# A change to a kernel

A Trainium2 kernel in raw Bass. Each change is traced through the code before it is run; then its result is given, and at the end why.

## The inputs

From the reference program:

~~~python
kernel_name = 'mk_adaln_ffn_d1_seqx_r2_2e9d1d'
~~~

The reference program's inputs, by name, type and shape:

~~~text
x: float32 [8, 512, 2048]
itok_B_0_23: int32 [8]
L0_cond_W: float32 [2048, 2048]
L0_cond_b: float32 [2048]
L0_cond_lora_As: float32 [32, 2048, 16]
L0_cond_lora_Bs: float32 [32, 16, 2048]
L0_ffn_route_w: float32 [8, 2048]
L0_ffn_A: float32 [8, 16, 2048]
L0_ffn_Bw: float32 [8, 2048, 16]
~~~

## The kernel

This version passes the check below. Lines that stand in the diff are not repeated here, as marked.

~~~python
from contextlib import ExitStack
import concourse.bass as bass
from concourse import mybir
ALU = mybir.AluOpType
ACT = mybir.ActivationFunctionType
AX_X = mybir.AxisListType.X
F32 = mybir.dt.float32
F32R = mybir.dt.float32r
I32 = mybir.dt.int32
P = 128
GROUP = 32
NGROUPS = P // GROUP
def adaln_ffn(nc, xT, slot_of, W, PT, bias, loraA, loraB, BwT, outT):
    NB, NQ, _, PC, T = xT.shape
    C = NQ * PC
    NP2 = C // 2
    NWB, NWH, _, WO, WI = W.shape
    E = 8
    R = 16
    ER = E * R
# ... lines 21 to 29 stand in the diff
    SRING = 4
    NWP = NWB * NWH
    PT_PARTS = [(0, 2), (2, 4), (4, 8), (8, 12), (12, 16)]
    NPT = len(PT_PARTS)
    OPEN = NWB // 2
    ORDER = [(blk, part) for part in range(NWH) for blk in range(OPEN)] + [
        (blk, part) for blk in range(OPEN, NWB) for part in range(NWH)]
    DONE = [max(n for n in range(NWP) if ORDER[n][0] == blk) + 1 for blk in range(NWB)]
    NPIECES = NB * NQ
    assert ER == P and WI == 2 * P and NWB == NP2 and NB * R == P and BIAS_ROW < GROUP
    ctx = ExitStack()
    with ctx:
        def sb(name, shape, dt=F32, scope=ctx):
            return scope.enter_context(nc.sbuf_tensor(name, shape, dt))
        def psum(name, shape):
            return ctx.enter_context(nc.psum_tensor(name, shape, F32))
        def sem(name):
            return ctx.enter_context(nc.semaphore(name))
        phase1 = ExitStack()
        w_ring = sb("w_ring", [P, WRING, WO, WI], F32, phase1)
        phase1.close()
        x_hi = sb("x_hi", [P, SRING, 2, T], F32R)
        x_lo = sb("x_lo", [P, SRING, 2, T], F32R)
        assert WRING == 2 * SRING and WO * WI == 2 * T
# ... lines 54 to 78 stand in the diff
        m_lo = sb("m_lo", [P, C, ER], F32R)
        ext = [sb(f"ext{i}", [P, C, GROUP]) for i in range(2)]
# ... lines 81 to 107 stand in the diff
        d_w = [sem(f"d_w{i}") for i in range(WRING)]
# ... lines 109 to 122 stand in the diff
        def x_landed(eng, k):
            eng.wait_ge(d_x[k % XRING], 16 * (k // XRING + 1))
        def x_pair(u, j):
# ... lines 126 to 138 stand in the diff
            if blk == 3:
                return [(bank_r, 6, 1), (bank_l, 7, 1)]
            return [(bank_out[blk % 2], 2 * blk, 2)]
        M_LOTS = [sum(len(w_banks(b)) for b in range(blk + 1)) for blk in range(NWB)]
        def out_banks(u, j):
            nt = UNITS[u][2]
            if nt == T:
                return bank_out[j % 2][:, :, :]
            return bank_out[j // 2 % 2][:, j % 2, :].rearrange("p (i t) -> p i t", i=2)
        def pairs_added(u, j):
            if UNITS[u][2] == T:
                return NP2 * u + j - 1
            if UNITS[u - 1][2] == T and j < 4:
                return NP2 * u - 1 + j // 2
            return NP2 * u + j - 3
        block = ctx.enter_context(nc.Block())
        @block.sync
        def _(sp):
            def load_w(n):
                if n >= WRING:
                    sp.wait_ge(t_w, n - WRING + 1)
                blk, part = ORDER[n]
                if n == 0:
                    sp.dma_start(w_ring[:, 0, 0:WO // 2, :], W[blk, part, :, 0:WO // 2, :]).then_inc(d_w_first, 16)
                    sp.dma_start(w_ring[:, 0, WO // 2:WO, :], W[blk, part, :, WO // 2:WO, :]).then_inc(d_w[0], 16)
                else:
                    sp.dma_start(w_ring[:, n % WRING, :, :], W[blk, part]).then_inc(d_w[n % WRING], 16)
            def load_x(k):
                slot = k % XRING
# ... lines 168 to 174 stand in the diff
                sp.wait_ge(v_out, (k + 1) * (PC // 2))
                sp.dma_start(outT[k // NQ, k % NQ], x_ring[:, k % XRING, :, :]).then_inc(d_out[k % XRING], 16)
            for n in range(NWP):
                load_w(n)
                if n in (1, 3, 5):
                    k = 2 + n // 2
                    c0, c1 = PT_PARTS[k]
                    sp.dma_start(pt[:, c0:c1, :], PT[:, c0:c1, :]).then_inc(d_pt[k], 16)
                if n == 7:
                    sp.dma_start(bias_sb[:, :], bias).then_inc(d_bias, 16)
                if n == BW_AT:
                    sp.dma_start(bw_raw, BwT).then_inc(d_bw, 16)
                if n >= NWP - 4 * NQ and n % 4 == 3:
                    load_x((n - NWP + 4 * NQ) // 4)
            for k in range(NQ, XRING):
                load_x(k)
            LAG = 2
            LAST = NPIECES - NQ
            for k in range(LAST):
                store(k)
                if k >= LAG and k - LAG + XRING < NPIECES:
                    load_x(k - LAG + XRING)
            for u in range(NB - 1, NU):
                b, t0, nt = UNITS[u]
                for j in range(NP2):
                    sp.wait_ge(v_out, NP2 * u + j + 1)
                    q, c = 2 * j // PC, 2 * j % PC
                    sp.dma_start(outT[b, q, :, c:c + 2, t0:t0 + nt], x_pair(u, j)).then_inc(d_last, 16)
            for s in range(XRING):
                sp.wait_ge(d_out[s], 16 * len(range(s, LAST, XRING)))
# ... lines 205 to 230 stand in the diff
                if u == 2:
                    pool.wait_ge(d_la, 16 * (NB - 2))
# ... lines 233 to 254 stand in the diff
                c0, c1 = PT_PARTS[k]
                act.dma_start(pt[:, c0:c1, :], PT[:, c0:c1, :]).then_inc(d_pt[k], 16)
            act.dma_start(slots[:, :], slot_of).then_inc(d_slots, 16)
            act.wait_ge(d_slots, 16)
            slot = [act.value_load(slots[0:1, b:b + 1], min_val=0, max_val=NSLOTS - 1) for b in range(NB)]
            def load_a(b0, b1):
                for b in range(b0, b1):
                    act.dma_start(la[:, b, :, :].rearrange("p c r -> p (c r)"),
                                  loraA[bass.ds(slot[b], 1), :, :].rearrange("s p n -> p (s n)")).then_inc(
                                      d_la0 if b < 2 else d_la, 16)
            def copy(out, in_, done):
                act.activation(out, in_, ACT.Copy).then_inc(done, 1)
            def m_block(n):
                act.wait_ge(t_w, DONE[n])
                for bank, c, k in w_banks(n):
                    sums = bank[:, :, 0:PN] if k == 2 else bank[:, 0:PN].unsqueeze(1)
                    copy(m_hi[:, c:c + k, :], sums[:, :, E:PN], a_m)
# ... lines 272 to 292 stand in the diff
                m_block(n)
            def split_hi(u, j):
                b, _, nt = UNITS[u]
                g = NP2 * u + j
                if u == 0 and j < SRING:
                    act.wait_ge(t_w, NWP - WRING + j + 1)
                elif g >= SRING:
                    act.wait_ge(t_main, g - SRING + 1)
                x_landed(act, NQ * b + 2 * j // PC)
                copy(x_hi[:, g % SRING, :, 0:nt], x_pair(u, j), a_xhi)
            for j in range(SRING):
# ... lines 304 to 336 stand in the diff
                dve.tensor_tensor(out, a, b, ALU.subtract).then_inc(done, 1)
            def m_block(n):
                for i, (bank, c, k) in enumerate(w_banks(n)):
                    sums = bank[:, :, 0:PN] if k == 2 else bank[:, 0:PN].unsqueeze(1)
                    dve.wait_ge(a_m, 3 * (M_LOTS[n] - len(w_banks(n)) + i + 1))
                    sub(m_lo[:, c:c + k, :], sums[:, :, E:PN], m_hi[:, c:c + k, :], v_m)
            dve.memset(warm[:, :], 0.0).then_inc(v_warm, 1)
            dve.wait_ge(d_bias, 16)
            for c in range(C):
                for k in range(NPT):
                    if c == PT_PARTS[k][0]:
                        dve.wait_ge(d_pt[k], 16)
                if c == 0:
                    dve.tensor_scalar(pb_sum[0][:, :], pt[:, 0, :], bias_sb[:, 0:1], None, ALU.mult).then_inc(v_pb, 1)
                else:
                    dve.wait_ge(v_pb, c)
# ... lines 353 to 371 stand in the diff
                m_block(n)
            def split_lo(u, j):
                nt = UNITS[u][2]
                g = NP2 * u + j
                if u == 0 and j < SRING:
                    dve.wait_ge(t_w, NWP - SRING + j + 1)
                elif g >= SRING:
# ... lines 379 to 430 stand in the diff
                dve.tensor_tensor(x, out_banks(u, j), x, ALU.add).then_inc(v_out, 1)
            dve.wait_ge(g_const, CONSTS)
            for j in range(SRING):
# ... lines 434 to 449 stand in the diff
                weigh_lo(u)
                if u >= 1:
                    for j in range(NP2 - HELD[u] + 1, NP2):
                        add_x(u - 1, j)
            for j in range(NP2):
                add_x(NU - 1, j)
        @block.tensor
        def _(pe):
            mm = pe.matmul
            def w_piece(n):
                blk, part = ORDER[n]
                if part == 0 and blk >= OPEN:
                    pe.wait_ge(v_m, M_LOTS[blk - OPEN if blk < OPEN + 2 else blk - 2])
                halves = ((0, WO // 2), (WO // 2, WO)) if n == 0 else ((0, WO),)
                for o0, o1 in halves:
                    if o1 == WO:
                        pe.wait_ge(d_w[n % WRING], 16 * (n // WRING + 1))
                    else:
                        pe.wait_ge(d_w_first, 16)
                    for i in range(2):
                        bank = w_banks(blk)[i][0][:, 0:PN] if len(w_banks(blk)) == 2 else w_banks(blk)[0][0][:, i, 0:PN]
                        for o in range(o0, o1):
                            k = part * WO + o
                            for p in range(NPT):
                                if blk == 0 and i == 0 and k == PT_PARTS[p][0]:
                                    pe.wait_ge(d_pt[p], 16)
                            last = mm(bank, w_ring[:, n % WRING, o, i * P:(i + 1) * P],
                                      pt[:, k, :], start=(k == 0), stop=(k == C - 1))
                last.then_inc(t_w, 1)
            pe.wait_ge(v_warm, 1)
            for _ in range(WARM_UP):
                mm(bank_h[:, :], warm[:, 0:P], warm[:, :], start=True, stop=True)
            for n in range(BP_AT):
                w_piece(n)
            pe.wait_ge(g_lb, 1)
            pe.wait_ge(v_m, M_LOTS[OPEN - 1])
            for c in range(C):
                last = mm(bank_l[:, 0:PN], lb_cols[:, c, :, :].rearrange("p b r -> p (b r)"), pt[:, c, :],
                          start=(c == 0), stop=(c == C - 1))
# ... lines 489 to 505 stand in the diff
                if u == 0 and j < 2:
                    pe.wait_ge(v_m, M_LOTS[-1])
                else:
                    pe.wait_ge(v_out, pairs_added(u, j))
                if u == 0 and j == 0:
                    pe.wait_ge(v_bw, 1)
                if j == 0:
                    pe.wait_ge(v_whlo, u + 1)
                hi, lo = wh_hi[u % 2][:, 0:nt], wh_lo[u % 2][:, 0:nt]
                for i in range(2):
                    o = slice((2 * j + i) * P, (2 * j + i + 1) * P)
                    out = out_banks(u, j)[:, i, :]
                    mm(out, bw_hi[:, o], hi, start=True, stop=False)
# ... lines 519 to 529 stand in the diff
                        if c % PC == 0:
                            x_landed(pe, NQ * b + c // PC)
                        if u == 0 and c % 2 == 0:
                            pe.wait_ge(a_m, 3 * M_LOTS[c // 2])
                        last = mm(bank_e[g * GROUP:(g + 1) * GROUP, 0:nt], ext[u % 2][:, c, :], x_pair(u, c // 2)[:, c % 2, :],
# ... lines 535 to 541 stand in the diff
                for j in range(NP2):
                    g = NP2 * u + j
                    pe.wait_ge(v_xlo, g + 1)
                    for i in range(2):
                        c = 2 * j + i
                        hi, lo = x_hi[:, g % SRING, i, 0:nt], x_lo[:, g % SRING, i, 0:nt]
                        mm(h, m_hi[:, c, :], hi, start=(c == 0), stop=False)
                        mm(h, m_hi[:, c, :], lo, start=False, stop=False)
                        last = mm(h, m_lo[:, c, :], hi, start=False, stop=(c == C - 1))
                    last.then_inc(t_main, 1)
                    if j == LOG_AT:
# ... lines 553 to 569 stand in the diff
            for j in range(NP2):
                out_pair(NU - 1, j)
def kernel(x, itok_B_0_23, L0_cond_W, L0_cond_b, L0_cond_lora_As, L0_cond_lora_Bs, L0_ffn_route_w, L0_ffn_A, L0_ffn_Bw):
    import numpy as np
    import concourse.bacc as bacc
    from concourse.bass_utils import run_bass_kernel_spmd
    x, slot_of, W, bias, loraA, loraB, route_w, A, Bw = (np.asarray(a) for a in (
        x, itok_B_0_23, L0_cond_W, L0_cond_b, L0_cond_lora_As, L0_cond_lora_Bs, L0_ffn_route_w, L0_ffn_A, L0_ffn_Bw))
    nb, t, d = x.shape
    dout, din = W.shape
    nslots, _, r = loraA.shape
    e = route_w.shape[0]
    c, pc, wblock, wo = d // P, 4, 2 * P, 4
    arrays = {
        "xT": x.reshape(nb, t, c // pc, pc, P).transpose(0, 2, 4, 3, 1),
        "slot_of": slot_of.reshape(1, nb),
        "W": W.reshape(dout // (wo * P), wo, P, din // wblock, wblock).transpose(3, 0, 2, 1, 4),
        "PT": np.concatenate([route_w, A.reshape(e * r, dout)]).reshape(e * r + e, dout // P, P).transpose(2, 1, 0),
        "bias": bias.reshape(dout // P, P).T,
        "loraA": loraA.reshape(nslots, c, P, r).transpose(0, 2, 1, 3).reshape(nslots, P, c * r),
        "loraB": loraB.reshape(nslots, r, dout // P, P).transpose(0, 3, 2, 1).reshape(nslots, P, dout // P * r),
        "BwT": Bw.transpose(0, 2, 1).reshape(e * r, dout),
    }
    arrays = {name: np.ascontiguousarray(a) for name, a in arrays.items()}
    nc = bacc.Bacc("TRN2", target_bir_lowering=False, num_devices=1)
    ins = [nc.dram_tensor(name, a.shape, mybir.dt.from_np(a.dtype), kind="ExternalInput").ap() for name, a in arrays.items()]
    outT = nc.dram_tensor("outT", arrays["xT"].shape, F32, kind="ExternalOutput").ap()
    adaln_ffn(nc, *ins, outT)
    got = run_bass_kernel_spmd(nc, [arrays], core_ids=[0]).results[0]["outT"]
    return np.ascontiguousarray(got.transpose(0, 4, 1, 3, 2).reshape(nb, t, d))
~~~

## The check

Each version is built for the chip and then run in the instruction-level simulator with its race detector on. The run must end, and the outputs must be finite and agree with the reference within bounds. A version can fail by a data race, a semaphore race, a deadlock, NaN or inf, wrong values, a read of memory that it has not written, or a refusal by the build. The simulator fills memory that was never written with NaN and refuses most reads of bytes that still belong to an earlier tile.

## Change 1, to the kernel above

~~~diff
--- before.py
+++ after.py
@@ -21,9 +21,7 @@
     PN = ER + E
     SCALING = 32 / R
     NSLOTS = loraA.shape[0]
-    TQ = T // P
     BIAS_ROW = E + R
-    BLK = T // GROUP
     STACK = 3 * GROUP
     XRING = 12
     WRING = 8
@@ -54,25 +52,25 @@
         x_ring = sb("x_ring", [P, XRING, PC, T])
         lb = x_ring[:, 8, :, :].rearrange("p c t -> p (c t)").rearrange("p (b c r) -> p b c r", b=NB, c=C)
         bw_raw = x_ring[:, 9, :, :].rearrange("p c t -> p (c t)")
-        place = x_ring[:, 10, 0:2, :].rearrange("p c t -> p (c t)").rearrange("p (b g j) -> p b g j", b=NB, g=NGROUPS)
         lb_cols = x_ring[:, 11, :, :].rearrange("p c t -> p (c t)").rearrange("p (c b r) -> p c b r", b=NB, c=C)
-        EARLY = range(8, 12)
+        EARLY = (8, 9, 11)
         phase1 = ExitStack()
         pt = sb("pt", [P, C, PN], F32, phase1)
-        g_a = sb("g_a", [P, NB, PN], F32, phase1)
+        g_a = sb("g_a", [GROUP, NB, PN], F32, phase1)
         bp = sb("bp", [P, PN], F32, phase1)
-        gz = sb("gz", [P, PN], F32, phase1)
+        pb = sb("pb", [1, PN], F32, phase1)
         warm = sb("warm", [P, T], mybir.dt.bfloat16, phase1)
-        z_route = sb("z_route", [P, PN], F32, phase1)
-        to_bias_row = sb("to_bias_row", [P, NGROUPS, GROUP], F32, phase1)
-        spread0 = sb("spread0", [P, E, R], F32, phase1)
+        ones = sb("ones", [P, 1], F32, phase1)
+        beats0 = sb("beats0", [P, E, R], F32, phase1)
         phase1.close()
-        e_part = sb("e_part", [GROUP, NGROUPS, T])
-        logt = sb("logt", [GROUP, BLK, GROUP])
+        e_top = sb("e_top", [2 * GROUP, T])
+        e_two = sb("e_two", [2 * GROUP, T])
+        e_odd = sb("e_odd", [GROUP, T])
+        e_sum = sb("e_sum", [GROUP, T])
         wh_hi = [sb(f"wh_hi{i}", [P, T], F32R) for i in range(2)]
         wh_lo = [sb(f"wh_lo{i}", [P, T], F32R) for i in range(2)]
-        h_sb = sb("h_sb", [P, T])
-        assert C * PN + NB * PN + 3 * PN + 2 * P + T // 2 <= 10 * T, "the second lot covers the first"
+        wh = sb("wh", [P, T])
+        assert C * PN + NB * PN + 2 * PN + P + 1 + T // 2 <= 9 * T, "the second lot covers the first"
         pb_sum = [sb(f"pb_sum{i}", [P, PN]) for i in range(2)]
         bias_sb = sb("bias_sb", [P, C])
         m_hi = sb("m_hi", [P, C, ER], F32R)
@@ -81,27 +79,22 @@
         la = sb("la", [P, NB, C, R])
         bw_hi = sb("bw_hi", [P, C * P], F32R)
         bw_lo = sb("bw_lo", [P, C * P], F32R)
-        g_st = sb("g_st", [P, NB, PN], F32R)
-        e_bias = sb("e_bias", [GROUP, 1])
+        g_st = sb("g_st", [STACK, NB, 3, ER], F32R)
+        g_h, g_own, g_rival = g_a[:, :, E:PN], g_a[:, :, 0:E].unsqueeze(3).broadcast_to([GROUP, NB, E, R]), (
+            g_a[:, :, 0:E].unsqueeze(2).broadcast_to([GROUP, NB, R, E]))
+        G_PARTS = ((0, g_h, lambda ap: ap), (1, g_own, lambda ap: ap.rearrange("p b (e r) -> p b e r", e=E)),
+                   (2, g_rival, lambda ap: ap.rearrange("p b (r e) -> p b r e", e=E)))
+        e_bias = sb("e_bias", [2 * GROUP, 1])
         e_st = sb("e_st", [STACK, T], F32R)
         slots = sb("slots", [1, NB], I32)
-        prefer = sb("prefer", [GROUP, E])
-        top = sb("top", [GROUP, BLK])
-        top_split = sb("top_split", [GROUP, BLK, 2], F32R)
-        is_top = sb("is_top", [GROUP, BLK, E])
-        score = sb("score", [GROUP, BLK, E])
-        best = sb("best", [GROUP, BLK])
-        one_hot = sb("one_hot", [GROUP, BLK, E])
-        spread = sb("spread", [P, ER], F32R)
-        w_tok = sb("w_tok", [GROUP, BLK, GROUP])
-        w_rows = sb("w_rows", [GROUP, T])
-        w_er = sb("w_er", [P, T], F32R)
+        beats = sb("beats", [P, ER], F32R)
+        all_beaten = sb("all_beaten", [P, 1])
+        ahead = sb("ahead", [P, T], F32R)
         bank_e = psum("bank_e", [P, T])
         bank_h = psum("bank_h", [P, T])
         bank_r = psum("bank_r", [P, T])
         bank_l = psum("bank_l", [P, T])
         bank_out = [psum(f"bank_out{i}", [P, 2, T]) for i in range(2)]
-        g_banks = [(bank_e, 0, 3), (bank_h, 3, 6), (bank_r, 6, NB)]
         d_slots, d_bias, d_bw, d_lb, d_la0, d_la = (sem(n) for n in ("d_slots", "d_bias", "d_bw", "d_lb", "d_la0", "d_la"))
         d_pt = [sem(f"d_pt{i}") for i in range(NPT)]
         d_w_first = sem("d_w_first")
@@ -109,14 +102,15 @@
         d_x = [sem(f"d_x{i}") for i in range(XRING)]
         d_out = [sem(f"d_out{i}") for i in range(XRING)]
         d_last = sem("d_last")
+        d_g = sem("d_g")
         g_zero, g_const, g_lb, g_ext = sem("g_zero"), sem("g_const"), sem("g_lb"), sem("g_ext")
-        g_sum = sem("g_sum")
-        t_pb, t_bp, t_g, t_w = (sem(n) for n in ("t_pb", "t_bp", "t_g", "t_w"))
-        t_ext, t_main, t_log, t_stack, t_route, t_out = (sem(n) for n in ("t_ext", "t_main", "t_log", "t_stack", "t_route", "t_out"))
-        a_spread, a_bp, a_ghi, a_bw, a_m = (sem(n) for n in ("a_spread", "a_bp", "a_ghi", "a_bw", "a_m"))
-        a_xhi, a_e, a_ehi, a_w, a_h, a_wh = (sem(n) for n in ("a_xhi", "a_e", "a_ehi", "a_w", "a_h", "a_wh"))
-        v_warm, v_pb, v_gz, v_g, v_glo, v_elo, v_bw, v_m, v_xlo, v_top, v_route, v_wh, v_whlo, v_out = (
-            sem(n) for n in ("v_warm", "v_pb", "v_gz", "v_g", "v_glo", "v_elo", "v_bw", "v_m", "v_xlo", "v_top", "v_route", "v_wh", "v_whlo", "v_out"))
+        t_pb, t_bp, t_w = (sem(n) for n in ("t_pb", "t_bp", "t_w"))
+        t_ext, t_main, t_log, t_rival, t_stack, t_count, t_out = (
+            sem(n) for n in ("t_ext", "t_main", "t_log", "t_rival", "t_stack", "t_count", "t_out"))
+        a_beats, a_bp, a_ghi, a_bw, a_m = (sem(n) for n in ("a_beats", "a_bp", "a_ghi", "a_bw", "a_m"))
+        a_xhi, a_top, a_odd, a_ehi, a_log, a_wh = (sem(n) for n in ("a_xhi", "a_top", "a_odd", "a_ehi", "a_log", "a_wh"))
+        v_warm, v_pb, v_glo, v_bw, v_m, v_xlo, v_two, v_sum, v_elo, v_ahead, v_w, v_wh, v_whlo, v_out = (
+            sem(n) for n in ("v_warm", "v_pb", "v_glo", "v_bw", "v_m", "v_xlo", "v_two", "v_sum", "v_elo", "v_ahead", "v_w", "v_wh", "v_whlo", "v_out"))
         UNITS = [(b, 0, T) for b in range(NB - 1)] + [(NB - 1, t, T // 2) for t in (0, T // 2)]
         NU = len(UNITS)
         HELD = [2] * (NU - 1) + [3]
@@ -126,13 +120,12 @@
             b, t0, nt = UNITS[u]
             k = NQ * b + 2 * j // PC
             return x_ring[:, k % XRING, 2 * j % PC:2 * j % PC + 2, t0:t0 + nt]
-        CONSTS = E + 1 + 1 + NGROUPS + 1 + 2
         WARM_UP = 6
         BW_AT = 19
-        BP_AT, G_AT = 20, 24
-        EHI_AT, ELO_AT, LOG_AT, W_AT = 5, 1, 4, 3
-        SUMS = 3
-        TOPS = 9
+        BP_AT = 20
+        TWO_AT, ODD_AT, SUM_AT, EHI_AT, ELO_AT = 0, 0, 1, 1, 2
+        LOG_AT, AHEAD_AT, COUNT_AT, W_AT = 4, 5, 6, 7
+        CONSTS = 1 + (2 + E - 1) + 1 + (E - 1) + 1
         def w_banks(blk):
             if blk == 2:
                 return [(bank_e, 4, 1), (bank_h, 5, 1)]
@@ -168,7 +161,7 @@
                 if k >= XRING:
                     sp.wait_ge(d_out[slot], 16 * (k // XRING))
                 elif slot in EARLY:
-                    sp.wait_ge(t_g, len(g_banks))
+                    sp.wait_ge(t_bp, 1)
                     sp.wait_ge(v_bw, 1)
                 sp.dma_start(x_ring[:, slot, :, :], xT[k // NQ, k % NQ]).then_inc(d_x[slot], 16)
             def store(k):
@@ -205,26 +198,28 @@
             sp.wait_ge(d_last, 16 * NP2 * (NU - NB + 1))
         @block.gpsimd
         def _(pool):
-            zeroed = (place, to_bias_row[:, :, :], z_route[:, :], e_bias[:, :], spread0[:, :, :], w_tok[:, :, :], w_er[:, :].bitcast(F32),
-                      ext[0][:, :, :], ext[1][:, :, :])
+            zeroed = (e_bias[:, :], g_a[:, :, :], ext[0][:, :, :], ext[1][:, :, :])
             for t in zeroed:
                 pool.memset(t, 0.0).then_inc(g_zero, 1)
-            for e in range(E):
-                pool.memset(prefer[:, e:e + 1], float(E - e)).then_inc(g_const, 1)
-            pool.wait_ge(g_zero, len(zeroed))
-            pool.memset(to_bias_row[:, :, BIAS_ROW:BIAS_ROW + 1], 1.0).then_inc(g_const, 1)
-            def where_zero(ap, value, base, pattern):
-                pool.affine_select(out=ap, in_=ap, compare_op=ALU.not_equal, fill=value, base=base,
-                                   pattern=pattern, channel_multiplier=1).then_inc(g_const, 1)
-            where_zero(place[:, :, :, E:E + R], SCALING, 0, [[-R, NB], [0, NGROUPS], [-1, R]])
-            where_zero(e_bias[:, :], 1.0, -BIAS_ROW, [[0, 1]])
-            for g in range(NGROUPS):
-                if g:
-                    pool.wait_ge(g_const, E + 3 + g)
-                where_zero(z_route[:, 0:E], 1.0, -GROUP * g, [[-1, E]])
-            where_zero(spread0[:, :, :], 1.0, 0, [[-1, E], [0, R]])
-            pool.wait_ge(g_const, CONSTS - 1)
-            where_zero(spread0[:, :, :], 1.0, -E, [[-1, E], [0, R]])
+            pool.memset(ones[:, :], 1.0).then_inc(g_const, 1)
+            pool.memset(beats0[:, :, :], 1.0).then_inc(g_zero, 1)
+            pool.memset(all_beaten[:, :], -0.5).then_inc(g_zero, 1)
+            pool.wait_ge(g_zero, len(zeroed) + 2)
+            def select(ap, keep, value, base, pattern, channel=1):
+                pool.affine_select(out=ap, in_=ap, compare_op=keep, fill=value, base=base,
+                                   pattern=pattern, channel_multiplier=channel).then_inc(g_const, 1)
+            select(e_bias[:, :], ALU.not_equal, 1.0, -BIAS_ROW, [[0, 1]])
+            select(g_a[:, :, 0:E], ALU.not_equal, 1.0, 0, [[0, NB], [-1, E]])
+            select(beats0[:, :, :], ALU.is_ge, 0.0, 0, [[-R, E], [0, R]])
+            pool.wait_ge(g_const, 4)
+            select(beats0[:, :, :], ALU.is_ge, 0.0, -1, [[R + 1, E], [0, R]], -1)
+            for e in range(1, E):
+                pool.wait_ge(g_const, 4 + e)
+                select(beats0[:, 0:e, :], ALU.not_equal, -1.0, -R * e, [[-1, e], [0, R]])
+            for e in range(1, E):
+                if e >= 2:
+                    pool.wait_ge(g_const, 4 + E + e - 2)
+                select(all_beaten[:, :], ALU.is_ge, e - 0.5, R * e - 1, [[0, 1]], -1)
             pool.wait_ge(d_lb, 16 * NB)
             pool.tensor_copy(lb_cols, lb.rearrange("p b c r -> p c b r")).then_inc(g_lb, 1)
             def load_ext(u):
@@ -233,22 +228,9 @@
                 if u >= 2:
                     pool.wait_ge(t_ext, u - 1)
                 pool.tensor_copy(ext[u % 2][:, :, E:E + R], la[:, UNITS[u][0], :, :]).then_inc(g_ext, 1)
-            def add_groups(u):
-                nt = UNITS[u][2]
-                part = e_part[:, :, 0:nt]
-                pool.wait_ge(a_e, NGROUPS * u + 2)
-                pool.tensor_tensor(part[:, 0, :], part[:, 0, :], part[:, 1, :], ALU.add).then_inc(g_sum, 1)
-                pool.wait_ge(a_e, NGROUPS * u + 4)
-                pool.tensor_tensor(part[:, 2, :], part[:, 2, :], part[:, 3, :], ALU.add).then_inc(g_sum, 1)
-                pool.wait_ge(g_sum, SUMS * u + 2)
-                pool.tensor_tensor(part[:, 0, :], part[:, 0, :], part[:, 2, :], ALU.add).then_inc(g_sum, 1)
             pool.wait_ge(d_la0, 16 * 2)
-            load_ext(0)
-            load_ext(1)
             for u in range(NU):
-                add_groups(u)
-                if u + 2 < NU:
-                    load_ext(u + 2)
+                load_ext(u)
         @block.scalar
         def _(act):
             for k in range(2):
@@ -272,21 +254,29 @@
                     for i in range(2):
                         copy(ext[i][:, c:c + k, 0:E], sums[:, :, 0:E], a_m)
             act.wait_ge(g_const, CONSTS)
-            copy(spread[:, :], spread0[:, :, :].rearrange("p e r -> p (e r)"), a_spread)
+            copy(beats[:, :], beats0[:, :, :].rearrange("p e r -> p (e r)"), a_beats)
             for n in range(NWB):
-                if n == 1:
+                if n == 0:
+                    act.wait_ge(t_w, 2)
                     for b in range(NB):
                         act.dma_start(lb[:, b, :, :].rearrange("p c r -> p (c r)"),
                                       loraB[bass.ds(slot[b], 1), :, :].rearrange("s p n -> p (s n)")).then_inc(d_lb, 16)
                     load_a(0, 2)
                 if n == BP_AT // NWH:
                     act.wait_ge(t_bp, 1)
-                    copy(bp[:, :], bank_l[:, 0:PN], a_bp)
-                if n == G_AT // NWH:
+                    act.activation(bp[:, :], bank_l[:, 0:PN], ACT.Copy, scale=float(SCALING)).then_inc(a_bp, 1)
+                    act.wait_ge(t_pb, 1)
+                    copy(pb[:, :], bank_r[0:1, 0:PN], a_bp)
+                    act.wait_ge(a_bp, 2)
+                    for b in range(NB):
+                        act.dma_start(g_a[E:E + R, b, :], bp[b * R:(b + 1) * R, :]).then_inc(d_g, 16)
+                    act.dma_start(g_a[BIAS_ROW:BIAS_ROW + 1, :, :], pb[:, :].unsqueeze(1).broadcast_to([1, NB, PN])).then_inc(d_g, 16)
                     load_a(2, NB)
                 if n == NWB - 1:
-                    act.wait_ge(v_g, len(g_banks))
-                    copy(g_st[:, :, :], g_a[:, :, :], a_ghi)
+                    act.wait_ge(d_g, 16 * (NB + 1))
+                    for k, part, form in G_PARTS:
+                        for i in range(2):
+                            copy(form(g_st[i * GROUP:(i + 1) * GROUP, :, k, :]), part, a_ghi)
                 if n == NWB - 2:
                     act.wait_ge(d_bw, 16)
                     copy(bw_hi[:, :], bw_raw, a_bw)
@@ -304,33 +294,35 @@
                 split_hi(0, j)
             for u, (b, _, nt) in enumerate(UNITS):
                 act.wait_ge(t_ext, u + 1)
-                act.activation(e_part[:, 0, 0:nt], bank_e[0:GROUP, 0:nt], ACT.Identity, bias=e_bias[:, 0:1]).then_inc(a_e, 1)
-                for g in range(1, NGROUPS):
-                    copy(e_part[:, g, 0:nt], bank_e[g * GROUP:(g + 1) * GROUP, 0:nt], a_e)
-                for j in range(SRING, NP2):
-                    split_hi(u, j)
+                if u >= 1:
+                    act.wait_ge(v_two, u)
+                act.activation(e_top[:, 0:nt], bank_e[2 * GROUP:4 * GROUP, 0:nt], ACT.Identity,
+                               bias=e_bias[:, 0:1]).then_inc(a_top, 1)
+                for j in range(NP2):
+                    if j == ODD_AT:
+                        act.wait_ge(v_two, u + 1)
+                        if u >= 1:
+                            act.wait_ge(v_sum, u)
+                        copy(e_odd[:, 0:nt], e_two[GROUP:2 * GROUP, 0:nt], a_odd)
+                    if j < SRING:
+                        split_hi(u, SRING + j)
+                    elif u + 1 < NU:
+                        split_hi(u + 1, j - SRING)
                     if j == EHI_AT:
-                        act.wait_ge(g_sum, SUMS * (u + 1))
+                        act.wait_ge(v_sum, u + 1)
                         if u >= 1:
                             act.wait_ge(t_stack, u)
-                        copy(e_st[0:GROUP, 0:nt], e_part[:, 0, 0:nt], a_ehi)
-                        copy(e_st[2 * GROUP:3 * GROUP, 0:nt], e_part[:, 0, 0:nt], a_ehi)
-                for j in range(SRING):
-                    if j == W_AT:
-                        act.wait_ge(v_route, u + 1)
+                        copy(e_st[0:GROUP, 0:nt], e_sum[:, 0:nt], a_ehi)
+                        copy(e_st[2 * GROUP:3 * GROUP, 0:nt], e_sum[:, 0:nt], a_ehi)
+                    if j == LOG_AT:
+                        act.wait_ge(t_log, u + 1)
                         if u >= 1:
-                            act.wait_ge(t_route, u)
-                        copy(w_er[0:GROUP, 0:nt], w_rows[:, 0:nt], a_w)
-                    if u + 1 < NU:
-                        split_hi(u + 1, j)
-                act.wait_ge(t_main, NP2 * (u + 1))
-                if u >= 1:
-                    act.wait_ge(v_whlo, u)
-                copy(h_sb[:, 0:nt], bank_h[:, 0:nt], a_h)
+                            act.wait_ge(v_whlo, u)
+                        copy(wh[:, 0:nt], bank_l[:, 0:nt], a_log)
                 act.wait_ge(v_wh, u + 1)
                 if u >= 2:
                     act.wait_ge(t_out, NP2 * (u - 1))
-                copy(wh_hi[u % 2][:, 0:nt], h_sb[:, 0:nt], a_wh)
+                copy(wh_hi[u % 2][:, 0:nt], wh[:, 0:nt], a_wh)
         @block.vector
         def _(dve):
             def sub(out, a, b, done):
@@ -353,19 +345,10 @@
                     dve.scalar_tensor_tensor(out=pb_sum[c % 2][:, :], in0=pt[:, c, :], scalar=bias_sb[:, c:c + 1],
                                              in1=pb_sum[(c - 1) % 2][:, :], op0=ALU.mult, op1=ALU.add).then_inc(v_pb, 1)
             for n in range(NWB):
-                if n == G_AT // NWH:
-                    dve.wait_ge(t_pb, 1)
-                    dve.tensor_tensor(gz[:, :], bank_r[:, 0:PN], z_route[:, :], ALU.add).then_inc(v_gz, 1)
-                    dve.wait_ge(v_gz, 1)
-                    for i, (bank, b0, b1) in enumerate(g_banks):
-                        dve.wait_ge(t_g, i + 1)
-                        sums = bank[:, 0:(b1 - b0) * PN].rearrange("p (b n) -> p b n", n=PN)
-                        dve.tensor_tensor(g_a[:, b0:b1, :], sums, gz[:, :].unsqueeze(1).broadcast_to([P, b1 - b0, PN]),
-                                          ALU.add).then_inc(v_g, 1)
                 if n == NWB - 1:
-                    dve.wait_ge(a_ghi, 1)
-                    low = slice(2 * GROUP, 3 * GROUP)
-                    sub(g_st[low, :, :], g_a[low, :, :], g_st[low, :, :], v_glo)
+                    for k, part, form in G_PARTS:
+                        dve.wait_ge(a_ghi, 2 * k + 1)
+                        sub(form(g_st[2 * GROUP:3 * GROUP, :, k, :]), part, form(g_st[0:GROUP, :, k, :]), v_glo)
                 if n == NWB - 2:
                     dve.wait_ge(a_bw, 1)
                     sub(bw_lo[:, :], bw_raw, bw_hi[:, :], v_bw)
@@ -379,52 +362,45 @@
                     dve.wait_ge(t_main, g - SRING + 1)
                 dve.wait_ge(a_xhi, g + 1)
                 sub(x_lo[:, g % SRING, :, 0:nt], x_pair(u, j), x_hi[:, g % SRING, :, 0:nt], v_xlo)
+            def sum_two(u):
+                nt = UNITS[u][2]
+                dve.wait_ge(a_top, u + 1)
+                if u >= 1:
+                    dve.wait_ge(a_odd, u)
+                dve.tensor_tensor(e_two[:, 0:nt], bank_e[0:2 * GROUP, 0:nt], e_top[:, 0:nt], ALU.add).then_inc(v_two, 1)
+            def sum_all(u):
+                nt = UNITS[u][2]
+                dve.wait_ge(a_odd, u + 1)
+                if u >= 1:
+                    dve.wait_ge(a_ehi, 2 * u)
+                dve.tensor_tensor(e_sum[:, 0:nt], e_two[0:GROUP, 0:nt], e_odd[:, 0:nt], ALU.add).then_inc(v_sum, 1)
             def split_e(u):
                 nt = UNITS[u][2]
                 dve.wait_ge(a_ehi, 2 * u + 1)
                 if u >= 1:
                     dve.wait_ge(t_stack, u)
-                sub(e_st[GROUP:2 * GROUP, 0:nt], e_part[:, 0, 0:nt], e_st[0:GROUP, 0:nt], v_elo)
-            def choose(u):
-                nt = UNITS[u][2]
-                k = nt // GROUP
-                over_e = lambda ap: ap.unsqueeze(2).broadcast_to([GROUP, k, E])
-                seen = logt[:, 0:k, 0:E]
-                hi, lo = top_split[:, 0:k, 0], top_split[:, 0:k, 1]
-                dve.wait_ge(t_log, u + 1)
-                n = TOPS * u
-                dve.transpose(logt[:, 0:k, :].rearrange("p k c -> p (k c)"), bank_l[0:GROUP, 0:nt]).then_inc(v_top, 1)
-                dve.wait_ge(v_top, n + 1)
-                dve.tensor_reduce(top[:, 0:k], seen, AX_X, ALU.max).then_inc(v_top, 1)
-                dve.wait_ge(v_top, n + 2)
-                dve.tensor_tensor(is_top[:, 0:k, :], seen, over_e(top[:, 0:k]), ALU.is_ge).then_inc(v_top, 1)
-                dve.tensor_copy(hi, top[:, 0:k]).then_inc(v_top, 1)
-                dve.wait_ge(v_top, n + 3)
-                dve.tensor_tensor(score[:, 0:k, :], is_top[:, 0:k, :], prefer[:, :].unsqueeze(1).broadcast_to([GROUP, k, E]),
-                                  ALU.mult).then_inc(v_top, 1)
-                dve.wait_ge(v_top, n + 4)
-                dve.tensor_tensor(lo, top[:, 0:k], hi, ALU.subtract).then_inc(v_top, 1)
-                dve.wait_ge(v_top, n + 5)
-                dve.tensor_reduce(best[:, 0:k], score[:, 0:k, :], AX_X, ALU.max).then_inc(v_top, 1)
-                dve.wait_ge(v_top, n + 7)
-                dve.tensor_tensor(one_hot[:, 0:k, :], score[:, 0:k, :], over_e(best[:, 0:k]), ALU.is_equal).then_inc(v_top, 1)
-                dve.wait_ge(v_top, n + 8)
-                dve.tensor_tensor(w_tok[:, 0:k, 0:2 * E].rearrange("p k (i e) -> p k i e", e=E),
-                                  one_hot[:, 0:k, :].unsqueeze(2).broadcast_to([GROUP, k, 2, E]),
-                                  top_split[:, 0:k, :].unsqueeze(3).broadcast_to([GROUP, k, 2, E]), ALU.mult).then_inc(v_top, 1)
-                dve.wait_ge(v_top, n + 9)
-                if u >= 1:
-                    dve.wait_ge(a_w, u)
-                dve.transpose(w_rows[:, 0:nt], w_tok[:, 0:k, :].rearrange("p k c -> p (k c)")).then_inc(v_route, 1)
+                sub(e_st[GROUP:2 * GROUP, 0:nt], e_sum[:, 0:nt], e_st[0:GROUP, 0:nt], v_elo)
+            def compare(u):
+                nt = UNITS[u][2]
+                dve.wait_ge(a_log, u + 1)
+                dve.wait_ge(t_rival, u + 1)
+                if u >= 1:
+                    dve.wait_ge(t_count, u)
+                dve.tensor_tensor(ahead[:, 0:nt], wh[:, 0:nt], bank_r[:, 0:nt], ALU.is_gt).then_inc(v_ahead, 1)
+            def weight(u):
+                nt = UNITS[u][2]
+                dve.wait_ge(t_count, u + 1)
+                dve.scalar_tensor_tensor(out=wh[:, 0:nt], in0=bank_r[:, 0:nt], scalar=all_beaten[:, 0:1], in1=wh[:, 0:nt],
+                                         op0=ALU.is_ge, op1=ALU.mult).then_inc(v_w, 1)
             def weigh(u):
                 nt = UNITS[u][2]
-                dve.wait_ge(a_h, u + 1)
-                dve.wait_ge(t_route, u + 1)
-                dve.tensor_tensor(h_sb[:, 0:nt], h_sb[:, 0:nt], bank_r[:, 0:nt], ALU.mult).then_inc(v_wh, 1)
+                dve.wait_ge(t_main, NP2 * (u + 1))
+                dve.wait_ge(v_w, u + 1)
+                dve.tensor_tensor(wh[:, 0:nt], bank_h[:, 0:nt], wh[:, 0:nt], ALU.mult).then_inc(v_wh, 1)
             def weigh_lo(u):
                 nt = UNITS[u][2]
                 dve.wait_ge(a_wh, u + 1)
-                sub(wh_lo[u % 2][:, 0:nt], h_sb[:, 0:nt], wh_hi[u % 2][:, 0:nt], v_whlo)
+                sub(wh_lo[u % 2][:, 0:nt], wh[:, 0:nt], wh_hi[u % 2][:, 0:nt], v_whlo)
             def add_x(u, j):
                 x = x_pair(u, j)
                 dve.wait_ge(t_out, NP2 * u + j + 1)
@@ -434,16 +410,22 @@
                 split_lo(0, j)
             for u in range(NU):
                 for j in range(NP2):
+                    if j == TWO_AT:
+                        sum_two(u)
+                    if j == SUM_AT:
+                        sum_all(u)
+                    if j == ELO_AT:
+                        split_e(u)
+                    if j == AHEAD_AT:
+                        compare(u)
+                    if j == W_AT:
+                        weight(u)
                     if j < SRING:
                         split_lo(u, SRING + j)
                     elif u + 1 < NU:
                         split_lo(u + 1, j - SRING)
                     if u >= 1 and 1 <= j <= NP2 - HELD[u]:
                         add_x(u - 1, j - 1)
-                    if j == ELO_AT:
-                        split_e(u)
-                    if j == LOG_AT:
-                        choose(u)
                 weigh(u)
                 if u >= 1:
                     add_x(u - 1, NP2 - HELD[u])
@@ -489,17 +471,8 @@
             last.then_inc(t_bp, 1)
             pe.wait_ge(v_pb, C)
             pe.wait_ge(g_const, CONSTS)
-            mm(bank_r[:, 0:PN], to_bias_row[:, :, :].rearrange("p g j -> p (g j)"), pb_sum[(C - 1) % 2][:, :],
-               start=True, stop=True).then_inc(t_pb, 1)
-            for n in range(BP_AT, G_AT):
-                w_piece(n)
-            pe.wait_ge(a_bp, 1)
-            pe.wait_ge(v_gz, 1)
-            for bank, b0, b1 in g_banks:
-                for b in range(b0, b1):
-                    last = mm(bank[:, (b - b0) * PN:(b - b0 + 1) * PN], place[:, b, :, :], bp[:, :], start=True, stop=True)
-                last.then_inc(t_g, 1)
-            for n in range(G_AT, NWP):
+            mm(bank_r[0:1, 0:PN], ones[:, :], pb_sum[(C - 1) % 2][:, :], start=True, stop=True).then_inc(t_pb, 1)
+            for n in range(BP_AT, NWP):
                 w_piece(n)
             def out_pair(u, j):
                 nt = UNITS[u][2]
@@ -519,11 +492,14 @@
                     mm(out, bw_hi[:, o], lo, start=False, stop=False)
                     last = mm(out, bw_lo[:, o], hi, start=False, stop=True)
                 last.then_inc(t_out, 1)
-            pe.wait_ge(v_glo, 1)
+            pe.wait_ge(v_glo, 3)
+            pe.wait_ge(a_ghi, 6)
+            pe.wait_ge(a_beats, 1)
             for u, (b, _, nt) in enumerate(UNITS):
                 pe.wait_ge(g_ext, u + 1)
                 if u >= 1:
-                    pe.wait_ge(a_e, NGROUPS * u)
+                    pe.wait_ge(a_top, u)
+                    pe.wait_ge(v_two, u)
                 for r in range(C // NGROUPS):
                     for g in range(NGROUPS):
                         c = r * NGROUPS + g
@@ -535,7 +511,7 @@
                                   start=(r == 0), stop=(r == C // NGROUPS - 1))
                 last.then_inc(t_ext, 1)
                 if u >= 1:
-                    pe.wait_ge(a_h, u)
+                    pe.wait_ge(v_wh, u)
                 else:
                     pe.wait_ge(v_m, M_LOTS[-1])
                 h = bank_h[:, 0:nt]
@@ -553,17 +529,17 @@
                         pe.wait_ge(a_ehi, 2 * (u + 1))
                         pe.wait_ge(v_elo, u + 1)
                         if u >= 1:
-                            pe.wait_ge(v_top, TOPS * (u - 1) + 1)
-                        mm(bank_l[:, 0:nt], g_st[0:STACK, b, 0:P], e_st[:, 0:nt], start=True, stop=True).then_inc(t_log, 1)
-                        mm(h, g_st[0:STACK, b, E:PN], e_st[:, 0:nt], start=False, stop=False).then_inc(t_stack, 1)
+                            pe.wait_ge(a_log, u)
+                            pe.wait_ge(v_w, u)
+                        e_all = e_st[:, 0:nt]
+                        mm(bank_l[:, 0:nt], g_st[:, b, 1, :], e_all, start=True, stop=True).then_inc(t_log, 1)
+                        mm(bank_r[:, 0:nt], g_st[:, b, 2, :], e_all, start=True, stop=True).then_inc(t_rival, 1)
+                        mm(h, g_st[:, b, 0, :], e_all, start=False, stop=False).then_inc(t_stack, 1)
                     if u >= 1 and 1 <= j <= NP2 - HELD[u]:
                         out_pair(u - 1, j - 1)
-                pe.wait_ge(a_w, u + 1)
-                if u >= 1:
-                    pe.wait_ge(v_wh, u)
-                else:
-                    pe.wait_ge(a_spread, 1)
-                mm(bank_r[:, 0:nt], spread[:, :], w_er[:, 0:nt], start=True, stop=True).then_inc(t_route, 1)
+                    if j == COUNT_AT:
+                        pe.wait_ge(v_ahead, u + 1)
+                        mm(bank_r[:, 0:nt], beats[:, :], ahead[:, 0:nt], start=True, stop=True).then_inc(t_count, 1)
                 if u >= 1:
                     for j in range(NP2 - HELD[u], NP2):
                         out_pair(u - 1, j)
~~~

### Trace

1. The diff, in order.
 - Constants: TQ and BLK go.
 - x_ring slot views: `place` (slot 10) goes, and EARLY becomes (8, 9, 11).
 - Phase-1 scratch: `g_a` is now [32, NB, PN]; `pb`, `ones` and `beats0` are new. The overlay becomes `e_top`, `e_two`, `e_odd`, `e_sum`, `wh`, with a new assert of 9*T.
 - `g_st` is [96, NB, 3, 128]; `beats`, `all_beaten` and `ahead` are new.
 - Semaphores are renamed, and `d_g` is new.
 - GpSimd: new constants; `add_groups` goes.
 - ScalarE: bp/pb copies, 9 DMAs into `g_a`, six `g_st` copies, and `e_top`/`e_odd`/`e_st`/`wh` copies.
 - VectorE: `sum_two`, `sum_all`, `compare`, `weight`, `weigh`.
 - TensorE: pb matmul, logits, rival and count matmuls.

2. Overlay size. NB*R == P gives NB=8. C=16, from `PT_PARTS` ending at 16. PN=136. `WO * WI == 2 * T` with WO=4 and WI=256 gives T=512. The first lot is 16*136 + 8*136 + 2*136 + 128 + 1 + 256 = 2176+1088+272+385 = 3921 words. The limit is 9*512 = 4608. The second lot has four e_ buffers, four wh_hi/lo and one wh: nine T-wide buffers. The assert holds.

3. Who of the second lot lands on live first-lot bytes? In words, pt is 0–2175, g_a 2176–3263, bp to 3399, pb to 3535, warm (bf16 512) to 3791, ones 3792, and beats0 3793–3920 (allocator padding may shift these slightly). e_top is 0–511, e_two to 1023, e_odd to 1535, e_sum to 2047, wh_hi0 to 2559, wh_hi1 to 3071, wh_lo0 to 3583, wh_lo1 to 4095, wh to 4607. The e_ buffers therefore overlie `pt`. ACT writes e_top after t_ext 1, and the ext matmuls come after all w_pieces on TensorE. VectorE's reads of pt end in the v_pb chain, and TensorE waits `v_pb, C`. e_* are safe.
 wh_hi0 overlies the tail of pt and part of g_a. g_a's readers are ACT copies and VectorE subs, and TensorE's `v_glo, 3` and `a_ghi, 6` precede t_ext, which ACT waits on. wh_lo0 and wh_lo1 overlie bp, pb, warm, ones and beats0. The bp DMAs are covered by ACT's `d_g` wait and beats0 by `a_beats`. These close by chains.

4. x_ring slots. `lb` is slot 8, `bw_raw` slot 9, `lb_cols` slot 11. The refill waits `t_bp, 1` and `v_bw, 1`. lb is read by the Pool copy, then g_lb, then the bp matmuls, then t_bp. lb_cols is read by those matmuls. bw_raw is read by ACT's bw_hi (a_bw precedes v_bw) and by VectorE. Slot 10 has no early tenant now. Closed.

5. GpSimd constants. `CONSTS = 1 + (2+8-1) + 1 + 7 + 1`: 1+9+1+7+1 = 19. Increments: ones 1, e_bias 1, g_a 1, beats0 first 1, beats0 second 1, loop e=1..7 gives 7, all_beaten gives 7. Total 1+1+1+1+1+7+7 = 19. The sum agrees.
 The `wait_ge(g_const, 4)` comes after ones, e_bias, g_a and the first select: exact. In the loop, e=1 waits 5 (the second select) and e=7 waits 11, after e=6. all_beaten for e=2 waits 4+8+0 = 12. After the beats0 loop the count is 12, so e=1 of all_beaten makes 13. Can 12 be met before e=1 of all_beaten completes? Yes: once beats0's last select is done, the count is 12 without it. But counting inclusive: ones, e_bias, g_a, first = 4; second = 5; the loop's seven = 12; all_beaten e=1 = 13. The wait for e=2 is `4 + E + e - 2` = 12, one short. Does that matter? Pool in-place selects on all_beaten touch the same partitions on the same Q7 core, so hardware order would hold per core.

6. Does the neighbouring code give the same measure? The removed code waited `E + 3 + g` before z_route g: prefer 8, to_bias_row 1, place 1, e_bias 1 and z_route 0 make 12 before g=1, and the wait is 8+3+1 = 12, exact. So that code waits for its predecessor each time. The beats0 loop does too: at e=2, 4+2 = 6 = 5+1, exact. The all_beaten loop is looser by one: e=2 waits 12 where 13 is needed, e=3 waits 13 where 14 is needed, up to e=7 at 17 where 18 is needed.

7. Is the previous select otherwise ordered? `select(all_beaten[:, :], ALU.is_ge, e - 0.5, R * e - 1, ...)` reads and writes all_beaten [P,1]. Each core k serves partitions 16k..16k+15, so select e+1 reads what the same core wrote in select e. The Trainium skill's GPSIMD page says only that a Pool instruction reading partitions that a different core wrote needs a wait on the producer's semaphore. Here core, partitions and address pattern are identical, so that hazard is absent. The first add of the chain (e=1) is ordered against the memset by g_zero `len(zeroed)+2`= 6.
 Does the code elsewhere rely on program order for the same partitions? Pool's `load_ext` copy follows its memset behind the g_zero wait, so every other dependent pair in this kernel carries a wait. The author's numbering in `4 + e` is exact, which makes the offset here one short of it.8. Is that leniency tenable under a race detector? The dependence is read-after-write on all_beaten[0:128, 0:1], select e to select e+1. The language rule lists same-engine waits as often required because pipelines are deep, and the Trainium skill's GPSIMD page says completion gates whatever waits on the semaphore and does not hold back the next Pool instruction. With g_const at 12, select e=2 may issue while select e=1 has not signalled. Nothing but queue order separates them. Step 7's same-core argument speaks for the silicon's values, not for the check's ordering by waits.

9. Routing values. The first beats0 select keeps p >= 16e and the second keeps p <= 17e-1, so column e holds +1 at rows 16e..16e+e-1, the rivals below e. The loop puts -1 at rows 16e+j in columns j<e. all_beaten is -0.5 for p<16 and e-0.5 beyond. Column e thus counts the lower rivals strictly beaten minus the higher ones ahead of it, compared with e-0.5: lowest-index argmax. Correct.

10. bank_r and bank_l. The pb matmul writes bank_r[0:1] after `v_m, M_LOTS[OPEN-1]`, so blk 3's sums are consumed; ACT copies it after t_pb, before DMAs gated by `a_bp, 2`. In unit u the rival matmul waits `v_w, u`, the count matmul waits `v_ahead, u+1`, and weight waits `t_count, u+1`: each access to bank_r is chained. bank_l is rewritten after `a_log, u`. bank_e is rewritten after a_top and v_two, and sum_two reads it only after a_top, so there is no two-engine overlap.

11. wh and e_st. ACT writes wh after `v_whlo, u`; weight and weigh chain through v_w and v_wh. compare reads wh after a_log, and weight overwrites it after t_count, which needs v_ahead. e_st is rewritten after t_stack. ahead is rewritten after t_count.

12. Deadlock, unit 0. ACT at j=0 waits v_two 1; VectorE sum_two needs only a_top 1, already issued. SUM_AT=1 needs a_odd, which ACT signals at j=0. ACT j=1 waits v_sum 1; VectorE j=2 needs a_ehi. TensorE j=4 needs v_elo, then t_log; ACT j=4 needs t_log; VectorE j=5 needs a_log and t_rival; TensorE j=6 needs v_ahead; VectorE j=7 needs t_count. No cycle.

13. Operand legality. `sub` into g_st[64:96] reads g_a and g_st[0:32], both starting in quadrant 0. sum_all reads e_two[0:32] and e_odd. No Pool operand lies in PSUM. Increment counts match: a_ghi 6, v_glo 3, d_g 16*9.

14. Weighing. Everything chained across engines closes. The place left open is the all_beaten chain: `pool.wait_ge(g_const, 4 + E + e - 2)` falls one below the predecessor's count for e=2..7, on every schedule, whereas the beats0 waits are exact. Unordered in-place accesses on one Pool queue would be reported before values are compared. The forecast is a data race, with some chance that the detector accepts queue order on one engine.

Verdict before the run: it fails with a data race (chance of passing: 22 in 100).

### Result

The version failed with a data race.

~~~text
RaceCondition: Single-core race (core 0)
READ(all_beaten) without proper synchronization with prior op WRITE(all_beaten) which is Pool instruction #24, but this READ is only synchronized with Pool instructions through #23.
Prior Instruction I-320 :  PL TensorScalarAffineSelect out=[dt.float32@all_beaten_set:[[1, 128], [1, 1]]] in=[R[Pool_val_1056964608_321], dt.float32@all_beaten_set:[[1, 128], [1, 1]]] base=15 pattern=[[0, 1]] channel_multiplier=-1 compare_op=AluOpType.is_ge fill_value=nan  update:S[g_const]++1
Current Instruction I-324 :  PL TensorScalarAffineSelect out=[dt.float32@all_beaten_set:[[1, 128], [1, 1]]] in=[R[Pool_val_1069547520_325], dt.float32@all_beaten_set:[[1, 128], [1, 1]]] base=31 pattern=[[0, 1]] channel_multiplier=-1 compare_op=AluOpType.is_ge fill_value=nan  update:S[g_const]++1
~~~

## Trying a fix

Step 6 found this. Pool #24, I-320 with base=15, is the all_beaten select for e=1; I-324 with base=31 is e=2. Its wait for 12 covers only #23; it needs 13, and e=3 to 7 need one more likewise. The beats0 waits are exact.

~~~diff
--- before.py
+++ after.py
@@ -219,5 +219,5 @@
             for e in range(1, E):
                 if e >= 2:
-                    pool.wait_ge(g_const, 4 + E + e - 2)
+                    pool.wait_ge(g_const, 4 + E + e - 1)
                 select(all_beaten[:, :], ALU.is_ge, e - 0.5, R * e - 1, [[0, 1]], -1)
             pool.wait_ge(d_lb, 16 * NB)
~~~

The waits for e=2 to 7 become 13 to 18, each the count that includes the preceding all_beaten select, so every in-place read follows its producer. No wait exceeds the increments already issued on Pool, and CONSTS stays 19, so no deadlock is added. The printed chains over the overlay, PSUM and wh close. The remaining risk is a second fault that the early stop hid, perhaps in unprinted lines or the numerical bounds. Chance of passing: 85 in 100.

The patched version passed the check.

The run confirms that raising the six waits of the `all_beaten` loop, now 13 to 18, is enough for the check; it does not show what a chip does with either version, since the patched version was not run on one. The patch cures the fault: each trip from e=2 on now waits for the select whose output it rereads, and the first trip rereads the memset that the `g_zero` wait covers. It takes back no part of the change and gives up only the overlap of neighbouring trips. The printed code shows no other place to mend.

## Why change 1 failed

An in-place select is both reader and writer, so on a shared counter each trip must wait for a count that includes its predecessor's own increment. That follows from the rule that a completion gates whatever waits on its semaphore and does not hold back the next Pool instruction. Before the change `all_beaten` did not exist, and the `z_route` chain that went waited for its predecessor exactly.

On a chip the harm is unclear. All these operands span partitions from 0, so each Q7 core rereads its own sixteen. The Trainium skill's GPSIMD page reports the stale read for partitions that a different core wrote. Not run.

The trace in hindsight. The forecast of a data race was right. Step 5 decided it, by finding the wait of 12 against 13 at e=2, and step 6 carried it to e=7, 17 against 18; both recount correctly. Step 8's question is settled for the check: order on one Pool queue did not stand in for the semaphore. It is not settled for silicon, where step 7's same-core argument stays untested. Step 7 also calls the e=1 operation an add, but it is an in-place select. The same step infers from `load_ext` alone that every other dependent pair carries a wait, which one pair cannot show. The patched version differs from the failing one only in this wait, and its pass agrees with the conclusions on routing values, overlay and deadlock in steps 2 to 4, 9 and 12.

To carry over. When a Pool instruction reads what an earlier Pool instruction wrote and waits on a counter that the queue's instructions raise in order, count the increments up to and including the producer's own. With no explicit drain and no other wait that covers the producer between the two, the wait must be at least that count, because the checker does not accept queue order in place of the wait; and it must be no more than the increments that can arrive before the waiting instruction runs, or it deadlocks.
